# A change to a kernel

A Trainium2 kernel in Tile. Each change is traced through the code before it is run; then its result is given, and at the end why.

## The inputs

From the reference program:

~~~python
kernel_name = 'mk_sandwich_d1_jaxref_r4_2d3a0d'
~~~

The reference program's inputs, by name, type and shape:

~~~text
L0_attn_x: float32 [4, 1024, 512]
L0_attn_Wq: float32 [512, 512]
L0_attn_Wv: float32 [512, 512]
L0_attn_Wo: float32 [512, 512]
L0_attn_Wg: float32 [512, 512]
L0_attn_ln_gamma: float32 [512]
L0_attn_ln_beta: float32 [512]
L0_attn_beta: float32 [16]
L0_ffn_gate_w: float32 [512, 1536]
L0_ffn_up_w: float32 [512, 1536]
L0_ffn_down_w: float32 [1536, 512]
L0_ffn_gate_scale: float32 [1536]
L0_ffn_up_scale: float32 [1536]
L0_ffn_down_scale: float32 [512]
~~~

## The kernel

This version passes the check below. Parts that the changes do not touch are left out, as marked.

~~~python
import math
from contextlib import ExitStack
import concourse.bass as bass
import concourse.tile as tile
from concourse import mybir
from concourse.bass import ds, ts
from concourse.masks import make_identity
from concourse._compat import with_exitstack
F32 = mybir.dt.float32
I32 = mybir.dt.int32
F32R = mybir.dt.float32r
F8 = mybir.dt.float8e4
AF = mybir.ActivationFunctionType
ALU = mybir.AluOpType
P = 128
EPS = 1e-5
TINY = 2.0**-126
@with_exitstack
def sandwich(
    ctx: ExitStack,
    tc: tile.TileContext,
    x: bass.AP,
# ... lines 23 to 38 left out
):
    nc = tc.nc
    NT, D = x.shape
    I = gate_w.shape[1]
    NC = D // P
    NI = I // P
    TB = 512
    NS = TB // P
    NB = NT // TB
    Q = 32
    NQ = P // Q
    const = ctx.enter_context(tc.tile_pool(name="const", bufs=1))
    wpool = ctx.enter_context(tc.tile_pool(name="weights", bufs=1))
    xpool = ctx.enter_context(tc.tile_pool(name="x", bufs=2 * NS))
    big = ctx.enter_context(tc.tile_pool(name="big", bufs=1))
    work = ctx.enter_context(tc.tile_pool(name="work", bufs=2))
    small = ctx.enter_context(tc.tile_pool(name="small", bufs=3))
    dram = ctx.enter_context(tc.tile_pool(name="dram", bufs=2 * NS, space=bass.MemoryType.DRAM))
    ps_a = ctx.enter_context(tc.tile_pool(name="ps_a", bufs=1, space=bass.MemoryType.PSUM))
    ps_f = ctx.enter_context(tc.tile_pool(name="ps_f", bufs=2, space=bass.MemoryType.PSUM))
    ps_d = ctx.enter_context(tc.tile_pool(name="ps_d", bufs=1, space=bass.MemoryType.PSUM))
    class InOrder:
        def __init__(self, engine):
            self.engine = engine
        def __getattr__(self, name):
            op = getattr(self.engine, name)
            return lambda *args, **kwargs: tc.keep_in_program_order(op(*args, **kwargs))
# ... lines 66 to 68 left out
    def load_x(t, s, queues):
        xt = xpool.tile([P, D], F32, tag="x", name=f"x_{t}_{s}")
        w = D // len(queues)
        for h, queue in enumerate(queues):
            queue.dma_start(xt[:, ts(h, w)], x[ds(t * TB + s * P, P), ts(h, w)])
        return xt
    x_first = [load_x(0, s, [sp, act]) for s in range(NS)]
    def load_const(src, cols, name, queue=None):
        t = const.tile([P, cols], F32, tag=name, name=name)
        (queue or sp).dma_start(t, src)
        return t
    def load_square(src, name):
        w = wpool.tile([P, NC, D], F32, tag=name, name=name)
        v = src.rearrange("(c p) f -> p c f", p=P)
        for h in range(2):
            sp.dma_start(w[:, 2 * h : 2 * h + 2, :], v[:, 2 * h : 2 * h + 2, :])
        return w
# ... lines 86 to 88 left out
    gate_sb = wpool.tile([P, NC, I], F32R, tag="gate_sb", name="gate_sb")
    up_sb = wpool.tile([P, NC, I], F32R, tag="up_sb", name="up_sb")
    down_sb = wpool.tile([P, NI, D], F32R, tag="down_sb", name="down_sb")
# ... lines 92 to 94 left out
    PW = 2 * NC * P
# ... lines 96 to 102 left out
    ident = const.tile([P, P], F32, tag="ident", name="ident")
    make_identity(nc, ident)
    mean_r = const.tile([P, P], F32R, tag="mean_r", name="mean_r")
    mean_w = mean_r.bitcast(F32)
    dve.memset(mean_w, 1.0 / D)
    eps_sb = const.tile([P, 1], F32, tag="eps_sb", name="eps_sb")
    dve.memset(eps_sb, EPS)
    nhalf = const.tile([P, NS], F32, tag="nhalf", name="nhalf")
    dve.memset(nhalf, -0.5)
    carry = const.tile([P, NC], F32, tag="carry", name="carry")
    over = const.tile([P, len(pieces)], F32, tag="over", name="over")
    total = const.tile([P, 1], F32, tag="total", name="total")
    lam = const.tile([P, NC], F32, tag="lam", name="lam")
    act.activation(lam[:, 0:1], eps_sb, AF.Exp)
    def decay():
        act.activation(lam, beta_sb, AF.Exp, scale=-math.log(2.0))
        dve.tensor_scalar(lam, lam, -1.0, 1.0, ALU.mult, ALU.add)
        dve.tensor_scalar(lam, lam, TINY, 1.0, ALU.max, ALU.min)
    def scratch(n):
        t = big.tile([P, 4, PW], F32, tag=f"x1n{n}", name=f"scr_{n}")
        return [t[:, j, :] for j in range(4)]
# ... lines 124 to 131 left out
    def as_dst(z, n):
        return z.rearrange("p (a b) -> p a b", a=2 if n % 3 == 2 else NC)
    def load_piece(n):
        sp.dma_start(as_dst(parts[places[n]], n), pieces[n][1])
    def load_next(n):
        for m in range(n + 1, len(pieces)):
            if freed_by[m] == n:
                load_piece(m)
# ... lines 140 to 155 left out
    rounding = round_weights()
    def rounds(n):
        for _ in range(n):
            next(rounding, None)
    def pass_over():
# ... lines 161 to 164 left out
        column = dram.tile([P, 1], I32, tag="beyond", name="beyond", bufs=1)
        sp.dma_start(column, bits)
        yield
        row = work.tile([P, TB], I32, tag="ret", name="row")[0:1, :P]
# ... lines 169 to 174 left out
    def stats(src, mv):
        st = small.tile([P, 6], F32, tag="st", name="st")
        dve.bn_stats(st, src)
        dve.bn_aggr(mv, st)
    def rstd_in_place(var, n):
        pool.tensor_scalar(var, var, EPS, 1.0, ALU.add, ALU.mult)
        pool.tensor_tensor(var, var, nhalf[:, :n], ALU.pow)
    def moments(src):
        mv = small.tile([P, 2], F32, tag="mv", name="mv")
        stats(src, mv)
        rstd_in_place(mv[:, 1:2], 1)
        return mv
    def center_scale(dst, src, mv):
        dve.tensor_scalar(dst, src, mv[:, 0:1], mv[:, 1:2], ALU.subtract, ALU.mult)
    def shift_scale(dst, src, mv):
        nb = small.tile([P, 1], F32, tag="nb", name="nb", bufs=1)
        act.activation(nb, mv[:, 0:1], AF.Identity, scale=-1.0)
        act.activation(nb, nb, AF.Identity, scale=mv[:, 1:2])
        act.activation(dst, src, AF.Identity, bias=nb, scale=mv[:, 1:2])
    def in_turn(row):
        if len(row.shape) == 3:
            return row.rearrange("p (k g) j -> p g j k", k=2)
        return row.rearrange("p (k u) -> p u k", k=2)
    def as_read(bank, groups=False):
        if groups:
            return bank.rearrange("p (g j k) -> p g j k", j=Q, k=2)
        return bank.rearrange("p (u k) -> p u k", k=2)
    def in_order(bank):
        return bank.rearrange("p (u k) -> p k u", k=2)
    def project(po, w, col, parts, tokens=slice(None)):
        out = po.rearrange("p (g j) -> p g j", j=Q) if len(parts[0].shape) == 4 else po
        for c in range(NC):
            for h, part in enumerate(parts):
                to, row = out[:, tokens], part[:, c, tokens]
                if len(parts) > 1:
                    to, row = as_read(to), in_turn(row)
                pe.matmul(
                    to, w[:, c, ts(col, P)], row,
                    start=(c == 0 and h == 0), stop=(c == NC - 1 and h == len(parts) - 1),
                )
    homes = {"pa0": ps_a, "pa1": ps_a, "pf": ps_f, "pd0": ps_d, "pd1": ps_d, "pd2": ps_d, "pd3": ps_d}
    pa_turn = [1]
    def ps_tile(name, home="pa"):
        if home == "pa":
            pa_turn[0] = 1 - pa_turn[0]
            home = f"pa{pa_turn[0]}"
        elif home[:2] == "pa":
            pa_turn[0] = int(home[2])
        return homes[home].tile([P, TB], F32, tag=home, name=name)
    def turn(src, name, home="pa"):
        pt = ps_tile(name, home).rearrange("p (c j) -> p c j", c=NC)
        for c in range(NC):
            pe.transpose(pt[:, c, :], src[:, ts(c, P)], ident)
        return pt
    def turn_by_blocks(dst, src, tag, name):
        t = work.tile([P, NQ, NC, Q], F32, tag=tag, name=name)
        dve.transpose(t, src.rearrange("p (c a i) -> p a c i", c=NC, a=NQ))
        m = dram.tile([P, NQ, NC, Q], F32, tag="turn", name=f"m{name}", bufs=3)
        for b in range(NQ):
            sp.dma_start(
                m[:, b].rearrange("(a i) c j -> i a (c j)", a=NQ),
                t[ts(b, Q)].rearrange("i a c j -> i a (c j)"),
            )
        return lambda: sp.dma_start(dst, m)
    FAST = 2
    H = TB // 2
    LOW = 2.0**-12
    TOP_MASK = -4096
# ... lines 243 to 248 left out
    class Splitter:
        def __init__(self):
            self.inputs = {"v": wvT, "q": wqT, "g": wgT}
            self.raw = {}
            self.slots, self.slot_of, self.at_work = [], {}, {}
        def by_chunk(self, ap):
            return ap.rearrange("p (c f) -> p c f", c=NC)
        def new_room(self):
            room = work.tile([P, 2, D], F32, tag="xn", name="split_room", bufs=1)
            self.room = room[:, 0], room[:, 1]
        def new_slots(self):
            pairs = [
                big.tile([P, 2, TB], F32R, tag="fuse", name=f"slot_{n}", bufs=3) for n in range(2)
            ]
            pairs.append(down_sb[:, NI - 2 : NI, :])
            self.slots = [(self.by_chunk(pair[:, 0]), self.by_chunk(pair[:, 1])) for pair in pairs]
            for w in (gate_sb, up_sb):
                self.slots.append((w[:, :, I - 2 * P : I - P], w[:, :, I - P : I]))
        def copy(self, n):
            k, c = units[n]
            parts = operands.setdefault((k, c), {})
            parts["top"] = dram.tile([P, D], F32, tag=f"top_{k}{c}", name=f"dtop_{k}{c}", bufs=1)
            if k == "o":
                sp.dma_start(parts["top"], woT[ts(c, P), :])
            else:
                src = self.inputs[k].rearrange("(c p) f -> p c f", p=P)[:, :, ts(c, P)]
                sp.dma_start(self.by_chunk(parts["top"]), src)
        def load(self, k):
            w = wpool.tile([P, NC, D], F32R, tag=f"w{k}_sb", name=f"w{k}_units")
            for c in range(NC):
                sp.dma_start(w.bitcast(F32)[:, :, ts(c, P)], self.by_chunk(operands[k, c]["top"]))
            self.raw[k] = w
        def split(self, n):
            k, c = units[n]
            if k == "o" and c == 0:
                w, top, low = wo_sb[:, c], self.room[0], self.room[1]
                diff = top
            elif k == "o" and c == 1:
                w = wo_sb[:, c]
                top = work.tile([P, D], F32, tag="rstd", name=f"top_o{c}", bufs=1)
                low = work.tile([P, D], F32, tag="ret", name=f"low_o{c}")
                diff = top
            elif k == "o":
                w, top = wo_parts["top"].bitcast(F32)[:, c], self.room[n % 2]
                low, diff = wo_parts["low"][:, c], top
            else:
                w, top = self.raw[k].bitcast(F32)[:, :, ts(c, P)], self.by_chunk(self.room[n % 2])
                low, diff = self.slot_of[k, c] = self.slots[len(self.slot_of) % len(self.slots)]
            dve.tensor_scalar(top.bitcast(I32), w.bitcast(I32), TOP_MASK, None, ALU.bitwise_and)
            dve.tensor_tensor(low, w, top, ALU.subtract)
            m = low.bitcast(F32)
            dve.scalar_tensor_tensor(diff, top, -LOW, m, ALU.mult, ALU.add)
            act.activation(low, m, AF.Copy, scale=1.0 / LOW)
            self.at_work[n] = {"diff": diff} if k == "o" and c > 1 else {"diff": diff, "low": low}
        def store(self, n):
            k, c = units[n]
            for part, ap in self.at_work.pop(n).items():
                t = dram.tile([P, D], F32, tag=f"{part}_{k}{c}", name=f"d{part}_{k}{c}", bufs=1)
                operands.setdefault((k, c), {})[part] = t
                sp.dma_start(t if k == "o" else self.by_chunk(t), ap if k == "o" else ap.bitcast(F32))
        def part(self, k, c, part):
            if part == "top":
                return self.raw[k][:, :, ts(c, P)]
            return self.slot_of[k, c][("low", "diff").index(part)]
        def keep(self, n):
            k, c = units[n]
            if c == 0:
                room = big.tile([P, 2, NC, D], F32R, tag="x1n0", name="wo_parts")
                wo_parts["top"], wo_parts["low"] = room[:, 0], room[:, 1]
            for part in ("top", "low"):
                if part in operands[k, c]:
                    sp.dma_start(wo_parts[part].bitcast(F32)[:, c], operands[k, c][part])
        times = {
            (0, 1, "end"): "c12", (0, 2, "end"): "c13", (0, 3, "end"): "c14", (0, 4, "end"): "c15",
            (0, 6, "end"): "s12", (0, 7, "start"): "k12", (0, 7, "end"): "s13", (0, 8, "start"): "k13",
            (0, 11, "mid"): "w12 w13 w14 w15", (1, 0, "start"): "r s14", (1, 0, "mid"): "s15",
            (1, 0, "end"): "k14", (1, 1, "start"): "k15",
        }
        def at(self, *when):
            do = {"c": self.copy, "s": self.split, "k": self.store, "w": self.keep}
            for what in self.times.get(when, "").split():
                if what == "r":
                    self.new_room()
                else:
                    do[what[0]](int(what[1:]))
    RING = 4
    fetched, taken, done = [0], [0], [-RING]
    rings = []
    def fetch_weights(count=1):
        done[0] += count
        while fetched[0] < min(done[0] + RING, len(stream)):
            n = fetched[0]
            k, c, part = stream[n]
            if n == 0:
                rings.append(wpool.tile([P, RING, D], F32R, tag="wv_sb", name="w_ring"))
            sp.dma_start(rings[0].bitcast(F32)[:, n % RING], operands[k, c][part])
            fetched[0] += 1
    def next_unit(*what):
        n = taken[0]
        assert stream[n] == what, (stream[n], what)
        taken[0] += 1
        return rings[0][:, n % RING]
    gaps = {
        -2: [("begin", "v", 0)], -1: [("end", "v", 0), ("begin", "v", 1)],
        0: [("end", "v", 1)], 1: [("begin", "v", 2)], 2: [("end", "v", 2), ("begin", "v", 3)],
        3: [("end", "v", 3)], 4: [("begin", "q", 0)], 5: [("end", "q", 0), ("begin", "q", 1)],
        6: [("end", "q", 1)], 7: [("begin", "q", 2)], 8: [("end", "q", 2), ("begin", "q", 3)],
        9: [("end", "q", 3)], 10: [("begin", "g", 0)], 12: [("end", "g", 0)],
        13: [("begin", "g", 1)], 14: [("end", "g", 1)], 15: [("begin", "g", 2)],
        16: [("end", "g", 2)], 17: [("begin", "g", 3)], 18: [("end", "g", 3)],
    }
    o_gaps = [
# ... lines 361 to 363 left out
    class Retention:
        def new_mids(self):
            if self.mids is None:
                self.mids = wpool.tile([P, 4, 2, H], F32, tag="wg_sb", name=f"mids_{self.t}")
            return self.mids
        def __init__(self, t, xt=None):
            self.t = t
            self.xt = xt or [load_x(t, s, [sp]) for s in range(NS)]
            self.mv = small.tile([P, NS, 2], F32, tag="mv4", name=f"mv4_{t}", bufs=2)
            self.pv, self.pq, self.pg, self.ret, self.g = {}, {}, {}, {}, {}
            self.po, self.mvo, self.x1n, self.ptx, self.kept = {}, {}, {}, {}, {}
            self.center = shift_scale if t < 2 else center_scale
            self.fast = t >= FAST
            self.passes = t > 0
            self.bank, self.top, self.flipped = {}, {}, {}
            self.y_low, self.y_diff, self.mids, self.y_top = None, None, None, {}
            self.o_rests, self.pt = {}, {}
        def stats(self, s):
            stats(self.xt[s], self.mv[:, s, :])
        def rstd(self, s=None):
            if s is None:
                rstd_in_place(self.mv[:, :, 1], NS)
            else:
                rstd_in_place(self.mv[:, s, 1:2], 1)
        def load_again(self):
            self.xt = [load_x(self.t, s, [sp]) for s in range(NS)]
        def new_xnT(self):
            if self.passes and not self.fast:
                home = down_sb[:, NI // 2 : NI // 2 + NC, :]
                self.xnT = home.rearrange("p a (g c j) -> p (a g) c j", c=NC, j=Q)
                self.low, self.diff = (w[:, :, I // 2 : I // 2 + TB] for w in (gate_sb, up_sb))
            else:
                kind = F32R if self.fast else F32
                self.xnT = big.tile([P, TB // Q, NC, Q], kind, tag="xnT", name=f"xnT_{self.t}")
            self.by_chunk = self.xnT.rearrange("p g c j -> p c g j")
        def shift(self):
            mean, rstd = self.mv[:, :, 0], self.mv[:, :, 1]
            pool.tensor_scalar(mean, mean, -1.0, 1.0, ALU.mult, ALU.mult)
            pool.tensor_tensor(mean, mean, rstd, ALU.mult)
        def norm_x(self, s, shifted=False):
            if self.fast:
                mean, rstd = self.mv[:, s, 0:1], self.mv[:, s, 1:2]
                act.activation(self.xt[s], self.xt[s], AF.Identity, bias=mean, scale=rstd)
                self.x1n[s] = self.xt[s]
                return
            xn = work.tile([P, D], F32, tag="tok", name=f"xn_{self.t}_{s}", bufs=4)
            if shifted:
                mean, rstd = self.mv[:, s, 0:1], self.mv[:, s, 1:2]
                act.activation(xn, self.xt[s], AF.Identity, bias=mean, scale=rstd)
            else:
                center_scale(xn, self.xt[s], self.mv[:, s, :])
            self.x1n[s] = xn
        def turn_x(self, s, home="pa"):
            self.ptx[s] = turn(self.x1n.pop(s), f"ptx_{self.t}_{s}", home)
        def keep_x(self, s, copy=act.copy):
            copy(self.by_chunk[:, :, ts(s, NQ)], self.ptx.pop(s).rearrange("p c (b j) -> p c b j", j=Q))
        def cut_x(self, s):
            x = self.ptx.pop(s)
            self.top[s] = top = work.tile([P, NC, P], F32, tag="tok", name=f"top_{self.t}_{s}", bufs=4)
            dve.tensor_scalar(top.bitcast(I32), x.bitcast(I32), TOP_MASK, None, ALU.bitwise_and)
            act.copy(self.by_chunk[:, :, ts(s, NQ)], top.rearrange("p c (b j) -> p c b j", j=Q))
            dve.tensor_tensor(self.low[:, :, ts(s, P)], x, top, ALU.subtract)
        def part_x(self, s):
            low = self.low[:, :, ts(s, P)].bitcast(F32)
            dve.scalar_tensor_tensor(
                self.diff[:, :, ts(s, P)], low, -1.0 / LOW, self.top.pop(s), ALU.mult, ALU.add
            )
        def flip_x(self, s):
            if s == 0:
                self.m = dram.tile([TB, D], F32, tag="turn_x", name=f"mx_{self.t}", bufs=2)
            if s:
                sq = self.xt[s - 1]
            else:
                sq = work.tile([P, D], F32, tag="tok", name=f"xs_{self.t}_{s}", bufs=4)
            dve.transpose(
                sq.rearrange("p (a c j) -> p a c j", a=NQ, c=NC),
                self.x1n.pop(s).rearrange("p (c a i) -> p a c i", c=NC, a=NQ),
            )
            self.flipped[s] = sq
        def store_x(self, s):
            sp.dma_start(self.m[ts(s, P), :], self.flipped.pop(s))
        def send_x(self, s):
            self.flip_x(s)
            self.store_x(s)
        def fetch_x(self, s=None):
            xnT = self.xnT.bitcast(F32)
            tokens, groups = (slice(None), slice(None)) if s is None else (ts(s, 2 * P), ts(s, 2 * P // Q))
            for a in range(NQ):
                sp.dma_start(
                    xnT[ts(a, Q), groups].rearrange("p g c j -> p g (c j)"),
                    self.m[tokens, ts(a, P)].rearrange("(g i) f -> i g f", i=Q),
                )
        def quarter(self, part, k):
            n = TB // Q // NS
            if part is self.xnT:
                return self.by_chunk[:, :, ts(k, n)]
            return part[:, :, ts(k, P)].rearrange("p c (g j) -> p c g j", j=Q)
        def low_of(self, k):
            if k == 0:
                self.low = wpool.tile([P, NC, TB], F32R, tag="wo_sb" if self.t > FAST else "wq_sb", name=f"low_{self.t}")
            if self.t == FAST and k < 2:
                if k == 0:
                    self.tops = work.tile([P, 2, D], F32, tag="xn", name=f"tops_{self.t}", bufs=1)
                top = self.tops[:, k, :]
            elif self.t > FAST and k == NS - 1:
                top = work.tile([P, 2, D], F32, tag="xn", name=f"top_{self.t}_{k}", bufs=1)[:, 0, :]
            elif k == NS - 2:
                top = work.tile([P, D], F32, tag="rstd", name=f"top_{self.t}_{k}", bufs=1)
            else:
                top = work.tile([P, D], F32, tag="ret", name=f"top_{self.t}_{k}")
            self.top[k] = top = top.rearrange("p (c g j) -> p c g j", c=NC, j=Q)
            x = self.quarter(self.xnT, k)
            dve.tensor_scalar(top.bitcast(I32), x.bitcast(I32), TOP_MASK, None, ALU.bitwise_and)
            dve.tensor_tensor(self.quarter(self.low, k), x.bitcast(F32), top, ALU.subtract)
        def diff_of(self, k):
            if k == 0:
                self.diff = wpool.tile([P, NC, TB], F32R, tag="wq_sb" if self.t > FAST else "wo_sb", name=f"diff_{self.t}")
            low = self.quarter(self.low, k).bitcast(F32)
            dve.scalar_tensor_tensor(
                self.quarter(self.diff, k), low, -1.0 / LOW, self.top.pop(k), ALU.mult, ALU.add
            )
        def pass_of(self, bank, k, c, part):
# ... lines 486 to 497 left out
            if self.fast:
                fetch_weights()
        def begin(self, k, c, home):
            bank = self.bank[k, c] = ps_tile(f"p{k}{c}_{self.t}", home)
            self.pass_of(bank, k, c, "top")
            self.pass_of(bank, k, c, "low")
            act.activation(bank, bank, AF.Copy, scale=1.0 + LOW)
        def end(self, k, c):
            bank = self.bank.pop((k, c))
            self.pass_of(bank, k, c, "diff")
            bank = in_order(bank)
            if k == "v":
                if c == 0:
                    self.y = big.tile([P, NC, TB], F32, tag="y", name=f"y_{self.t}")
                start = 0.0 if (self.t * TB) % seq == 0 else carry[:, c : c + 1]
                for h in range(2):
                    y = self.y[:, c, ts(h, H)]
                    dve.tensor_tensor_scan(
                        y, lam[:, c : c + 1].to_broadcast([P, H]), bank[:, h], start,
                        ALU.mult, ALU.add,
                    )
                    start = y[:, H - 1 : H]
                dve.tensor_copy(carry[:, c : c + 1], self.y[:, c, TB - 1 : TB])
            elif k == "q":
                y = self.y
                yc = y[:, c, :].rearrange("p (h f) -> p h f", h=2)
                dve.tensor_tensor(yc, bank, yc, ALU.mult)
                if c == 0:
                    self.sum = work.tile([P, TB], F32, tag="rstd", name=f"ysum_{self.t}", bufs=1)
                elif c == 1:
                    pool.tensor_tensor(self.sum, y[:, 0, :], y[:, 1, :], ALU.add)
                else:
                    pool.tensor_tensor(self.sum, self.sum, y[:, c, :], ALU.add)
            else:
                act.activation(self.new_mids()[:, c], bank, AF.Silu)
        def gap(self, n):
            for what, k, c in gaps.get(n, ()):
                if what == "end":
                    self.end(k, c)
                else:
                    self.begin(k, c, f"pa{c % 2}")
        def mid(self, c):
            return self.new_mids()[:, c].rearrange("p h f -> p (h f)")
        def split_y(self, *chunks):
            if self.y_low is None:
                self.y_low = wpool.tile([P, NC, TB], F32R, tag="wq_sb", name=f"y_low_{self.t}")
            for c in chunks:
                dve.tensor_tensor(
                    self.y_low[:, c, :], self.y[:, c, :], self.y_top[c].bitcast(F32), ALU.subtract
                )
        def cut_y(self, *chunks):
            for c in chunks:
                self.y_top[c] = xpool.tile([P, TB], F32R, tag="x", name=f"y_top_{self.t}_{c}")
                top = work.tile([P, TB], F32, tag="ret", name=f"y_cut_{self.t}_{c}")
                y = self.y[:, c, :]
                dve.tensor_scalar(top.bitcast(I32), y.bitcast(I32), TOP_MASK, None, ALU.bitwise_and)
                act.copy(self.y_top[c], top)
        def rest_of_y(self):
            self.y_diff = big.tile([P, NC, TB], F32R, tag="y", name=f"y_diff_{self.t}")
            for c in range(NC):
                dve.scalar_tensor_tensor(
                    self.y_diff[:, c, :], self.y_low[:, c, :].bitcast(F32), -1.0 / LOW,
                    self.y_top[c].bitcast(F32), ALU.mult, ALU.add,
                )
        def o_gap(self, n):
            for part, s in o_gaps[n]:
                self.o_pass(part, s)
# ... lines 565 to 587 left out
        def v(self, c, home="pa", tokens=slice(None)):
            if c not in self.pv:
                self.pv[c] = ps_tile(f"pv_{self.t}_{c}", home)
            project(self.pv[c], wv_sb, c, [self.by_chunk], tokens)
        def scan(self, c):
            self.ret[c] = ret = work.tile([P, TB], F32, tag="ret", name=f"ret_{self.t}_{c}")
            first = (self.t * TB) % seq == 0
            dve.tensor_tensor_scan(
                ret,
                lam[:, c : c + 1].to_broadcast([P, TB]),
                self.pv.pop(c),
                0.0 if first else carry[:, c : c + 1],
                ALU.mult,
                ALU.add,
            )
            dve.tensor_copy(carry[:, c : c + 1], ret[:, TB - 1 : TB])
        def q(self, c, home="pa", tokens=slice(None)):
            if c not in self.pq:
                self.pq[c] = ps_tile(f"pq_{self.t}_{c}", home)
            project(self.pq[c], wq_sb, c, [self.by_chunk], tokens)
        def y_of(self, c):
            if c == 0:
                self.y = big.tile([P, NC, TB], F32, tag="y", name=f"y_{self.t}")
                self.sum = work.tile([P, TB], F32, tag="rstd", name=f"ysum_{self.t}", bufs=1)
            y = self.y
            dve.tensor_tensor(y[:, c, :], self.pq.pop(c), self.ret.pop(c), ALU.mult)
            if c == 1:
                pool.tensor_tensor(self.sum, y[:, 0, :], y[:, 1, :], ALU.add)
            elif c > 1:
                pool.tensor_tensor(self.sum, self.sum, y[:, c, :], ALU.add)
        def halves(self):
            self.hi, self.lo = (
                work.tile([P, TB], F32R, tag="ret", name=f"half_{self.t}") for _ in range(2)
            )
            act.copy(self.hi, self.sum)
            dve.tensor_tensor(self.lo, self.sum, self.hi, ALU.subtract)
        def average(self, dst):
            if self.t == 0:
                pe.matmul(dst, mean_w, self.sum, start=True, stop=True)
            else:
                pe.matmul(dst, mean_r, self.hi, start=True, stop=False)
                pe.matmul(dst, mean_r, self.lo, start=False, stop=True)
        def mean(self):
            self.mu = ps_tile(f"mu_{self.t}", "pa1" if self.fast else "pa")
            self.average(self.mu)
        def center_y(self):
            y = self.y
            self.sum = work.tile([P, TB], F32, tag="rstd", name=f"sqsum_{self.t}", bufs=1)
            for c in range(NC):
                dve.tensor_tensor(y[:, c, :], y[:, c, :], self.mu, ALU.subtract)
                if c == 0:
                    act.activation(self.sum, y[:, 0, :], AF.Square)
                else:
                    sq = work.tile([P, TB], F32, tag="ret", name=f"sq_{self.t}_{c}")
                    act.activation(sq, y[:, c, :], AF.Square)
                    pool.tensor_tensor(self.sum, self.sum, sq, ALU.add)
        def var(self):
            var = ps_tile(f"var_{self.t}", "pa0" if self.fast else "pa")
            self.average(var)
            by_block = "p (b j) -> p b j"
            turned = work.tile([P, TB], F32, tag="ret", name=f"var_{self.t}")
            turned = turned.rearrange(by_block, j=Q)
            dve.transpose(turned, var.rearrange(by_block, j=Q))
            self.column = work.tile([P, TB // Q], F32, tag="ret", name=f"roots_{self.t}")
            act.activation(self.column, turned[:, :, 0], AF.Sqrt, bias=eps_sb)
        def rstd_y(self):
            dve.reciprocal(self.column, self.column)
            self.sum = work.tile([P, TB], F32, tag="rstd", name=f"rstd_{self.t}", bufs=1)
            dve.transpose(
                self.sum.rearrange("p (b j) -> p b j", j=Q),
                self.column.unsqueeze(2).to_broadcast([P, TB // Q, Q]),
            )
        def gate(self, c, home="pa"):
            self.pg[c] = ps_tile(f"pg_{self.t}_{c}", home)
            project(self.pg[c], wg_sb, c, [self.by_chunk])
        def silu(self, c):
            home = big if c == 3 else work
            tag, bufs = ("fuse", 3) if home is big else ("sg", 3)
            self.g[c] = home.tile([P, TB], F32, tag=tag, name=f"g_{self.t}_{c}", bufs=bufs)
            act.activation(self.g[c], self.pg.pop(c), AF.Silu)
        def g_of(self, c, home="pa"):
            self.gate(c, home)
            self.silu(c)
        def scale_y(self, c):
            y = self.y
            dve.scalar_tensor_tensor(
                y[:, c, :], y[:, c, :], gamma_sb[:, c : c + 1], self.sum, ALU.mult, ALU.mult
            )
        def gate_y(self, c):
            y = self.y[:, c, :]
            if self.passes:
                g = self.mid(c)
            else:
                g = self.g.pop(c)
            dve.scalar_tensor_tensor(y, y, lnb_sb[:, c : c + 1], g, ALU.add, ALU.mult)
        def z(self, c):
            self.scale_y(c)
            self.gate_y(c)
        def o(self, s, home="pa"):
            self.po[s] = ps_tile(f"po_{self.t}_{s}", home)
            for c in range(NC):
                pe.matmul(
                    self.po[s], self.y[:, c, ts(s, P)], wo_sb[:, c, :],
                    start=(c == 0), stop=(c == NC - 1),
                )
        def o_moments(self, s):
            self.mvo[s] = moments(self.po[s])
        def x1_of(self, s):
            self.x1n[s] = work.tile([P, D], F32, tag="tok", name=f"x1n_{self.t}_{s}", bufs=4)
            center = shift_scale if self.fast else self.center
            to, po = self.x1n[s], self.po.pop(s)
            if self.fast:
                to, po = to.rearrange("p (k u) -> p k u", k=2), in_order(po)
            center(to, po, self.mvo[s])
            pool.tensor_tensor(self.xt[s], self.xt[s], self.x1n[s], ALU.add)
            self.kept[s] = dram.tile([P, D], F32, tag="kept", name=f"kept_{self.t}_{s}")
            sp.dma_start(self.kept[s], self.xt[s])
        def x1_moments(self, s):
            self.mvo[s] = moments(self.xt[s])
        def x1n_of(self, s, center=None):
            (center or self.center)(self.x1n[s], self.xt[s], self.mvo.pop(s))
        def new_x1nT(self):
            home = "x1n1" if self.t else "x1n0"
            self.x1nT = big.tile([P, 2, NC, TB], F32R, tag=home, name=f"x1nT_{self.t}")
        def turn_x1n(self, s, home="pa"):
            self.pt[s] = turn(self.x1n.pop(s), f"pt1_{self.t}_{s}", home)
        def move_x1n(self, s):
            x1n = self.x1n.pop(s)
            dst = x1n.rearrange("p (b c j) -> p b c j", b=NQ, c=NC)
            self.pt[s] = dst.rearrange("p b c j -> p c b j")
            return turn_by_blocks(dst, x1n, "ret", f"xs1_{self.t}_{s}")
        def part(self, h, s):
            part = self.x1nT[:, h, :, ts(s, P)]
            if len(self.pt[s].shape) == 4:
                part = part.rearrange("p c (b j) -> p c b j", j=Q)
            return part
        def upper_of(self, s):
            act.copy(self.part(0, s), self.pt[s])
        def rest_of(self, s):
            dve.tensor_tensor(self.part(1, s), self.pt[s], self.part(0, s), ALU.subtract)
            self.pt.pop(s)
    class Ffn:
        def __init__(self, a):
            self.t, self.kept = a.t, a.kept
            self.parts = [a.x1nT[:, 0], a.x1nT[:, 1]]
            self.f, self.g = {}, {}
            self.last = self.t == NB - 1
            self.lag = 4 if self.last else 2
            self.x1, self.d = [], [None] * NS
            if self.last:
                self.more = [
                    big.tile([P, 2, 2, TB], F32R, tag=tag, name=f"more_{tag}") for tag in ("xnT", "y")
                ]
        def gate(self, i):
            pg = ps_f.tile([P, TB], F32, tag="pf", name=f"pfg_{self.t}_{i}")
            project(pg, gate_sb, i, self.parts)
            self.g[i] = work.tile([P, TB], F32, tag="sg", name=f"gate_{self.t}_{i}", bufs=3)
            act.activation(self.g[i], pg, AF.Silu, scale=gs_sb[:, i : i + 1])
        def up(self, i):
            self.pu = ps_f.tile([P, TB], F32, tag="pf", name=f"pfu_{self.t}_{i}")
            project(self.pu, up_sb, i, self.parts)
        def fuse(self, i):
            g = self.g[i]
            dve.scalar_tensor_tensor(g, self.pu, us_sb[:, i : i + 1], g, ALU.mult, ALU.mult)
            k = i % 7
            if self.last and k > 2:
                f = self.more[(k - 3) // 2][:, (k - 3) % 2, :, :]
            else:
                f = big.tile([P, 2, TB], F32R, tag="fuse", name=f"fuse_{self.t}_{i}", bufs=3)
            act.copy(f[:, 0, :], g)
            self.f[i] = f
        def rest(self, i):
            f = self.f[i]
            dve.tensor_tensor(f[:, 1, :], self.g.pop(i), f[:, 0, :], ALU.subtract)
        def sums(self):
            self.pds = [ps_tile(f"pd_{self.t}_{s}", f"pd{s}") for s in range(NS)]
        def down(self, i, tokens=None):
            f = self.f[i]
            for s in range(NS) if tokens is None else tokens:
                for h in range(2):
                    pe.matmul(
                        as_read(self.pds[s]), in_order(f[:, h, :])[:, s // 2, ts(s % 2, P)],
                        down_sb[:, i, :].rearrange("p (k u) -> p u k", k=2),
                        start=(i == 0 and h == 0), stop=(i == NI - 1 and h == 1),
                    )
        def fetch(self, first=0, last=NS):
            for s in range(first, last):
                x1 = xpool.tile([P, D], F32, tag="x", name=f"x1_{self.t}_{s}")
                sp.dma_start(x1, self.kept[s])
                self.x1.append(x1)
        def scale(self, s):
            if s == 0:
                self.mv = small.tile([P, NS, 2], F32, tag="mv4", name=f"mvd_{self.t}", bufs=2)
            self.d[s] = work.tile([P, D], F32, tag="tok", name=f"d_{self.t}_{s}", bufs=4)
            halves = "p (k u) -> p k u"
            dve.tensor_tensor(
                self.d[s].rearrange(halves, k=2), in_order(self.pds[s]), ds_sb.rearrange(halves, k=2),
                ALU.mult,
            )
        def stats(self, s):
            stats(self.d[s], self.mv[:, s, :])
        def rstd(self, s=None):
            if s is None:
                rstd_in_place(self.mv[:, :, 1], NS)
            else:
                rstd_in_place(self.mv[:, s, 1:2], 1)
        def shift(self):
            mean, rstd = self.mv[:, :, 0], self.mv[:, :, 1]
            pool.tensor_scalar(mean, mean, -1.0, 1.0, ALU.mult, ALU.mult)
            pool.tensor_tensor(mean, mean, rstd, ALU.mult)
        def norm_shifted(self, s):
            mean, rstd = self.mv[:, s, 0:1], self.mv[:, s, 1:2]
            act.activation(self.d[s], self.d[s], AF.Identity, bias=mean, scale=rstd)
        def root(self, s):
            var = self.mv[:, s, 1:2]
            act.activation(var, var, AF.Sqrt, bias=eps_sb)
        def inverse(self, s):
            var = self.mv[:, s, 1:2]
            dve.reciprocal(var, var)
        def norm(self, s, center=center_scale):
            center(self.d[s], self.d[s], self.mv[:, s, :])
        def add(self, s, engine=pool):
            if engine is dve and s == NS - 1:
                return self.add_halves(s)
            engine.tensor_tensor(self.d[s], self.d[s], self.x1[s], ALU.add)
            self.store(s)
        def add_halves(self, s):
            for h, queue in enumerate((sp, act)):
                cols = ts(h, D // 2)
                dve.tensor_tensor(self.d[s][:, cols], self.d[s][:, cols], self.x1[s][:, cols], ALU.add)
                queue.dma_start(out[ds(self.t * TB + s * P, P), cols], self.d[s][:, cols])
        def store(self, s):
            sp.dma_start(out[ds(self.t * TB + s * P, P), :], self.d[s])
    def warm(n):
        for _ in range(n):
            pe.matmul(idle, mean_w, mean_w, start=True, stop=True)
    idle = ps_d.tile([P, P], F32, tag="pd0", name="idle")
    splitter = Splitter()
# ... lines 826 to 843 left out
    for s in range(NS):
        for later_s in {0: (1,), 2: (3,)}.get(s, ()):
            a.stats(later_s)
            a.rstd(later_s)
# ... lines 848 to 855 left out
        if s == 1:
            warm(2)
            a.v(0, "pf", early)
        if s == 3:
            a.v(1, "pf", early)
    decay()
    for n in range(4):
# ... lines 863 to 865 left out
    wo_sb = load_square(woT, "wo_sb")
    a.v(0, "pf", later)
    a.scan(0)
    a.v(1, "pf", later)
    a.scan(1)
    b.stats(0)
    a.q(0)
    a.y_of(0)
    b.stats(1)
    b.stats(2)
    a.q(1)
    a.y_of(1)
    b.stats(3)
    b.rstd()
    b.shift()
    splitter.split(8)
    for s in range(NS):
        b.norm_x(s, True)
    a.v(2, "pf")
    a.scan(2)
    splitter.split(9)
    splitter.store(8)
    a.q(2)
    a.y_of(2)
    splitter.split(10)
    splitter.store(9)
    b.new_xnT()
    b.turn_x(0, "pd0")
    b.turn_x(1, "pd1")
    a.v(3, "pf")
    a.scan(3)
    splitter.load("v")
    for n in range(2, 4):
        load_piece(n)
    for n in range(4, 8):
        splitter.copy(n)
    splitter.store(10)
    b.turn_x(2, "pd2")
    b.turn_x(3, "pd3")
    b.cut_x(0)
    a.q(3)
    splitter.load("q")
    for n in range(4, 7):
        load_piece(n)
    a.y_of(3)
    splitter.split(11)
    b.cut_x(1)
    a.g_of(0, "pf")
    a.mean()
    a.center_y()
    splitter.store(11)
    a.g_of(1, "pf")
    b.cut_x(2)
    b.cut_x(3)
    rounds(3)
    a.g_of(2, "pf")
    splitter.split(0)
    a.gate(3, "pf")
    a.silu(3)
    a.var()
    for s in range(NS):
        b.part_x(s)
    a.rstd_y()
    splitter.store(0)
    for c, home in enumerate(("pa0", "pf", "pf", "pa1")):
        b.begin("g", c, home)
    for c in range(NC):
        a.z(c)
    rounds(3)
    for c in range(NC):
        b.end("g", c)
    splitter.split(1)
    rounds(3)
    a.o(0, "pd0")
    splitter.split(2)
    splitter.store(1)
    a.o_moments(0)
    a.x1_of(0)
    rounds(2)
    a.o(1, "pd1")
    splitter.split(3)
    splitter.store(2)
    a.o_moments(1)
    a.x1_moments(0)
    a.x1_of(1)
    a.x1n_of(0)
    rounds(1)
    a.o(2, "pd2")
    rounds(3)
    splitter.split(4)
    a.o_moments(2)
    a.x1_moments(1)
    a.x1_of(2)
    a.x1n_of(1)
    splitter.store(3)
    a.o(3, "pd3")
    a.new_x1nT()
    b.begin("v", 0, "pf")
    a.turn_x1n(0)
    a.upper_of(0)
    a.o_moments(3)
    a.x1_moments(2)
    a.x1_of(3)
    a.x1n_of(2)
    a.rest_of(0)
    b.begin("v", 1, "pf")
    a.turn_x1n(1)
    a.upper_of(1)
    b.end("v", 0)
    splitter.split(5)
    splitter.store(4)
    b.begin("v", 2, "pd0")
    a.rest_of(1)
    b.end("v", 1)
    a.turn_x1n(2)
    a.upper_of(2)
    b.begin("v", 3, "pd1")
    a.x1_moments(3)
    a.x1n_of(3)
    a.rest_of(2)
    b.end("v", 2)
    splitter.split(6)
    splitter.store(5)
    b.begin("q", 0, "pd2")
    b.end("v", 3)
    b.begin("q", 1, "pd3")
    a.turn_x1n(3)
    a.upper_of(3)
    b.end("q", 0)
    splitter.split(7)
    splitter.store(6)
    a.rest_of(3)
    b.begin("q", 2, "pf")
    b.end("q", 1)
    b.begin("q", 3, "pf")
    b.end("q", 2)
    rounds(3)
    b.end("q", 3)
    splitter.store(7)
    rounds(3)
    l = None
    for t in range(NB):
        f, n = Ffn(a), None
        fast = b is not None and b.fast
        for i in range(NI):
            if t > 0 and (t > 1 or i) and not (fast and i == 11):
                (f if i else l).rest((i - 1) % NI)
            if t == 0 and i == 0:
                n = Retention(2)
            if t > 0 and b and i == 0 and t < NB - 2:
                n = Retention(t + 2)
            if l and not n and i == 0:
                l.fetch()
            if n and t and i == 1:
                n.stats(2)
                n.stats(3)
                n.rstd()
                n.shift()
            if l and i == 2:
                for s in range(NS if b else NS // 2):
                    l.scale(s)
            if l and not b and i == 3:
                for s in range(NS // 2, NS):
                    l.scale(s)
            if l and not b and i in (6, 7):
                for s in range(2 * i - 12, 2 * i - 10):
                    l.norm(s)
                    l.add(s)
            if fast and i == 3:
                l.stats(3)
                l.rstd()
                l.shift()
            if t == 0 and i == 4:
                b.z(0)
            if t == 0 and 7 <= i < 10:
                b.x1_moments(i - 7)
            f.gate(i)
            if t == 0 and i in (5, 6):
                n.norm_x(2 * i - 10, True)
                n.norm_x(2 * i - 9, True)
            if fast and i < 7:
                b.gap(3 * i)
            if fast and 7 <= i < 10:
                b.o_gap(3 * i - 21)
            if t == 0 and i == 7:
                n.fetch_x()
            splitter.at(t, i, "start")
            if n and t and i == 2:
                n.store_x(2)
                n.store_x(3)
            if n and t and i == 7:
                n.fetch_x(1)
            if fast and i == 8:
                b.o_moments(0)
                b.o_moments(1)
                b.x1_of(0)
                b.x1_of(1)
            if n and t and i == 8:
                n.low_of(0)
                n.low_of(1)
            if fast and i == 2:
                l.stats(0)
            if fast and i == 6:
                b.gate_y(3)
                b.cut_y(3)
            if t == 0 and i == 1:
                b.halves()
            if t == 0 and i == 3:
                b.var()
            if t == 0 and i == 4:
                b.z(1)
            if t == 0 and i == 5:
                b.z(2)
                b.z(3)
            if t == 0 and 6 <= i < 10:
                b.o(i - 6)
            if t == 0 and i == 8:
                b.new_x1nT()
            if t == 0 and 7 <= i < 10:
                b.x1n_of(i - 7)
            if t == 0 and 7 <= i < 9:
                b.move_x1n(i - 7)()
            if t == 0 and 8 <= i < 10:
                b.upper_of(i - 8)
            if t == 0 and 6 <= i < 9:
                b.o_moments(i - 6)
            if fast and i == 9:
                b.x1_moments(0)
                b.x1_moments(1)
                b.x1n_of(0, shift_scale)
                b.x1n_of(1, shift_scale)
                if n:
                    n.diff_of(0)
                    n.diff_of(1)
            if fast and i == 10:
                b.x1_of(2)
                b.x1_of(3)
            f.up(i)
            if n and i == 11:
                n.gap(-2)
            if fast and i == 11:
                b.new_x1nT()
            f.fuse(i)
            if t == 0 and i == 1:
                b.mean()
                b.center_y()
            if t == 0 and i == 2:
                b.halves()
            if t == 0 and i == 9:
                load = b.move_x1n(2)
                load()
                b.o_moments(3)
            if t == 0 and i == 10:
                b.x1_moments(3)
            if b and i == (11 if t else 10):
                b.x1n_of(3, center_scale)
            if fast and i == 11:
                f.rest(10)
            if t == 0 and i == 10:
                b.upper_of(2)
            if fast and i == 9:
                b.o_moments(2)
                loads = [b.move_x1n(s) for s in range(2)]
            if fast and i == 11:
                for s in range(2):
                    b.upper_of(s)
                    b.rest_of(s)
            if t == 0 and i == 3:
                b.rstd_y()
            if fast and i == 4:
                b.halves()
            if fast and i < 6:
                b.gap(3 * i + 1)
# ... lines 1139 to 1145 left out
            if fast and i == 3:
                b.halves()
                l.norm_shifted(0)
                l.norm_shifted(1)
# ... lines 1150 to 1160 left out
            if fast and i == 7:
                b.rest_of_y()
            splitter.at(t, i, "mid")
            if t == NB - 1 and 1 < i < 5:
                next(passing, None)
            if n and t and i == 2:
                l.fetch(0, 2)
            if fast and 7 <= i < 10:
                b.o_gap(3 * i - 20)
            if fast and i == 9:
                for load in loads:
                    load()
                b.o_moments(3)
            if n and t and i == 8:
                n.low_of(2)
                n.low_of(3)
            if t == 0 and i == 10:
                n.diff_of(0)
                n.diff_of(1)
            if fast and i == 10:
                b.x1_moments(2)
                b.x1_moments(3)
                b.x1n_of(2)
                if n:
                    n.diff_of(2)
                    n.diff_of(3)
            if t == 0:
                rounds(3 if 0 < i < 6 else 6 if i < 8 else 0)
                if i < 11:
                    f.rest(i)
                if 0 < i < 5:
                    n.stats(i - 1)
                if i == 4:
                    n.rstd()
                    n.shift()
                if i == 8:
                    n.low_of(0)
                    n.low_of(1)
                if i in (9, 10):
                    n.low_of(i - 7)
            if l and not b and i in (4, 5):
                l.stats(2 * i - 8)
                l.stats(2 * i - 7)
                if i == 5:
                    l.rstd()
            if n and i == 6:
                n.new_xnT()
            if t == 0 and 6 <= i < 10:
                b.x1_of(i - 6)
            if t == 0 and 8 <= i < 11:
                b.rest_of(i - 8)
            if n and t > 0 and i in (6, 7):
                if i == 6:
                    n.fetch_x(0)
            if fast and i == 6:
                b.load_again()
            if t == 0 and i in (5, 6):
                n.send_x(2 * i - 10)
                n.send_x(2 * i - 9)
            if t == 0 and i == 10:
                n.diff_of(2)
                n.diff_of(3)
            if t == 0 and i == 8:
                fetch_weights(RING)
            if i == f.lag:
                f.sums()
# ... lines 1227 to 1238 left out
            if n and i == 11:
                if t:
                    b.turn_x1n(2, "pf")
                    b.upper_of(2)
                    b.rest_of(2)
                b.turn_x1n(3, "pf")
                b.upper_of(3)
                b.rest_of(3)
# ... lines 1247 to 1255 left out
            if fast and i == 4:
                b.var()
                b.gap(14)
                b.rstd_y()
# ... lines 1260 to 1264 left out
            if n and i == 11:
                n.gap(-1)
                if t == 0:
                    f.rest(11)
            splitter.at(t, i, "end")
            if n and t and i == 0:
                n.stats(0)
# ... lines 1272 to 1303 left out
def round_exactly(ctx: ExitStack, tc: tile.TileContext, kept, weights, names):
    nc = tc.nc
    const = ctx.enter_context(tc.tile_pool(name="units", bufs=1))
    neg_low = const.tile([P, 1], F32, tag="neg_low", name="neg_low")
    nc.vector.memset(neg_low, -(2.0**-6))
    low_unit = const.tile([P, 1], F32, tag="low_unit", name="low_unit")
    nc.vector.memset(low_unit, 1.5 * 2.0**14)
    rounded = []
    with tc.tile_pool(name="pieces", bufs=3) as pool:
        for src, name in zip(weights, names):
            dst = kept.tile(list(src.shape), F32, tag=name, name=name)
            for r in range(src.shape[0] // P):
                w = pool.tile([P, src.shape[1]], F32, tag="w", name=f"{name}_w_{r}")
                c = pool.tile([P, src.shape[1]], F32, tag="c", name=f"{name}_c_{r}")
# ... lines 1318 to 1332 left out
def retention_ffn_sandwich(ctx: ExitStack, tc: tile.TileContext, *args):
    nc = tc.nc
    out, seq = args[-2:]
    kept = ctx.enter_context(tc.tile_pool(name="flag", bufs=1, space=bass.MemoryType.DRAM))
    flag = kept.tile([1, 1], I32, tag="flag", name="flag")
    sandwich(tc, *args, flag=flag)
    beyond = nc.values_load(flag, min_val=0, max_val=0x7F800000)
    with tc.If(beyond != 0):
        with tc.tile_pool(name="rounded", bufs=1, space=bass.MemoryType.DRAM) as kept_rounded:
            weights = round_exactly(tc, kept_rounded, args[8:11], ("gate_w8", "up_w8", "down_w8"))
            sandwich(tc, *args[:8], *weights, *args[11:])
def kernel(**inputs):
# ... lines 1345 to 1347 left out
    def given(name):
        return _np.asarray(inputs[name])
    def by_partition(a):
        return a.reshape(-1, P).T
    x = given("L0_attn_x")
    B, L, D = x.shape
# ... lines 1354 to 1372 left out
    for name, a in laid.items():
        a = _np.ascontiguousarray(a)
        arrays[f"in_{name}"] = a
        args.append(nc.dram_tensor(f"in_{name}", a.shape, mybir.dt.from_np(a.dtype), kind="ExternalInput").ap())
    out = nc.dram_tensor("out_0", (B * L, D), F32, kind="ExternalOutput").ap()
# ... lines 1378 to 1382 left out
~~~

## The check

Each version is built for the chip and then run in the instruction-level simulator with its race detector on. The run must end, and the outputs must be finite and agree with the reference within bounds. A version can fail by a data race, a semaphore race, a deadlock, NaN or inf, wrong values, a read of memory that it has not written, or a refusal by the build. The simulator fills memory that was never written with NaN and refuses most reads of bytes that still belong to an earlier tile. Tile gives a tile its slot at its first write; tiles of one tag take their slots in the order in which the code first writes them, while other ready work may be reordered; a deadlock over slots is found when the kernel is built.

## Change 1, to the kernel above

~~~diff
--- before.py
+++ after.py
@@ -320,7 +320,7 @@
                     sp.dma_start(wo_parts[part].bitcast(F32)[:, c], operands[k, c][part])
         times = {
             (0, 1, "end"): "c12", (0, 2, "end"): "c13", (0, 3, "end"): "c14", (0, 4, "end"): "c15",
-            (0, 6, "end"): "s12", (0, 7, "start"): "k12", (0, 7, "end"): "s13", (0, 8, "start"): "k13",
+            (0, 6, "mid"): "s12", (0, 7, "start"): "k12", (0, 7, "fill"): "s13", (0, 8, "start"): "k13",
             (0, 11, "mid"): "w12 w13 w14 w15", (1, 0, "start"): "r s14", (1, 0, "mid"): "s15",
             (1, 0, "end"): "k14", (1, 1, "start"): "k15",
         }
@@ -894,6 +894,7 @@
     b.turn_x(1, "pd1")
     a.v(3, "pf")
     a.scan(3)
+    rounds(3)
     splitter.load("v")
     for n in range(2, 4):
         load_piece(n)
@@ -925,6 +926,7 @@
     a.var()
     for s in range(NS):
         b.part_x(s)
+    rounds(3)
     a.rstd_y()
     splitter.store(0)
     for c, home in enumerate(("pa0", "pf", "pf", "pa1")):
@@ -961,6 +963,7 @@
     a.o(3, "pd3")
     a.new_x1nT()
     b.begin("v", 0, "pf")
+    b.begin("v", 1, "pf")
     a.turn_x1n(0)
     a.upper_of(0)
     a.o_moments(3)
@@ -968,10 +971,9 @@
     a.x1_of(3)
     a.x1n_of(2)
     a.rest_of(0)
-    b.begin("v", 1, "pf")
+    b.end("v", 0)
     a.turn_x1n(1)
     a.upper_of(1)
-    b.end("v", 0)
     splitter.split(5)
     splitter.store(4)
     b.begin("v", 2, "pd0")
@@ -997,9 +999,10 @@
     a.rest_of(3)
     b.begin("q", 2, "pf")
     b.end("q", 1)
+    rounds(1)
     b.begin("q", 3, "pf")
     b.end("q", 2)
-    rounds(3)
+    rounds(2)
     b.end("q", 3)
     splitter.store(7)
     rounds(3)
@@ -1039,7 +1042,15 @@
                 b.z(0)
             if t == 0 and 7 <= i < 10:
                 b.x1_moments(i - 7)
+            if t == 0 and 7 <= i < 10:
+                splitter.at(t, i, "fill")
+                for k in {8: (0, 1), 9: (2,)}.get(i, ()):
+                    n.low_of(k)
             f.gate(i)
+            if t == 0 and i == 1:
+                b.halves()
+            if t == 0 and 0 < i < 8:
+                rounds(2)
             if t == 0 and i in (5, 6):
                 n.norm_x(2 * i - 10, True)
                 n.norm_x(2 * i - 9, True)
@@ -1068,10 +1079,6 @@
             if fast and i == 6:
                 b.gate_y(3)
                 b.cut_y(3)
-            if t == 0 and i == 1:
-                b.halves()
-            if t == 0 and i == 3:
-                b.var()
             if t == 0 and i == 4:
                 b.z(1)
             if t == 0 and i == 5:
@@ -1109,6 +1116,10 @@
             if t == 0 and i == 1:
                 b.mean()
                 b.center_y()
+            if t == 0 and i == 3:
+                b.var()
+            if t == 0 and i == 10:
+                n.low_of(3)
             if t == 0 and i == 2:
                 b.halves()
             if t == 0 and i == 9:
@@ -1185,7 +1196,7 @@
                     n.diff_of(2)
                     n.diff_of(3)
             if t == 0:
-                rounds(3 if 0 < i < 6 else 6 if i < 8 else 0)
+                rounds({0: 4, 7: 3}.get(i, 1 if i < 7 else 0))
                 if i < 11:
                     f.rest(i)
                 if 0 < i < 5:
@@ -1193,11 +1204,6 @@
                 if i == 4:
                     n.rstd()
                     n.shift()
-                if i == 8:
-                    n.low_of(0)
-                    n.low_of(1)
-                if i in (9, 10):
-                    n.low_of(i - 7)
             if l and not b and i in (4, 5):
                 l.stats(2 * i - 8)
                 l.stats(2 * i - 7)
~~~

### Trace

1. The hunks in order, with what each touches.
- `times`: `s12` moves from `(0, 6, "end")` to `(0, 6, "mid")`. `s13` moves to a new key `(0, 7, "fill")`. Touches tag "xn" (the room), tags "rstd" and "ret", and `wo_sb`.
- `rounds(3)` after `a.scan(3)` and `rounds(3)` before `a.rstd_y()`: rounding of gate/up/down weights, scratch tags x1n0/x1n1.
- `b.begin("v", 1, "pf")` moves above `a.turn_x1n(0)`, and `b.end("v", 0)` moves above `a.turn_x1n(1)`. Touches the two pf banks, pa, and tag "y".
- `rounds(3)` becomes `rounds(1)` plus `rounds(2)` around `begin("q", 3)`/`end("q", 2)`.
- Loop top: `splitter.at(t, i, "fill")`, with `low_of(0)`, `low_of(1)` at i=8 and `low_of(2)` at i=9, before `f.gate(i)`.
- After `f.gate(i)`: `b.halves()` at i=1, and `rounds(2)` for i=1..7.
- `b.var()` at i=3 moves behind `f.fuse(3)`; `low_of(3)` at i=10 goes behind `f.fuse(10)`.
- The later `rounds` count changes, and the old `low_of` calls are removed.

2. Rounds total. `PW = 2 * NC * P` = 1024 with NC=4. The loop and its i=11 tail give NI=12, so I=1536. Each matrix is 6144 elements per partition, or 6 pieces, and three matrices make 18. `n % 3 == 2` marks the down pieces. The old printed calls before the loop add to 3+3+3+2+1+3+3+3 = 21. The old loop gives 6 at i=0, 15 over i=1..5 and 12 over i=6,7, which is 33, so the total is 54, or three steps per piece. The new preloop is 27. The new loop gives 4 at i=0, 14 from `rounds(2)`, 6 over i=1..6 and 3 at i=7, which is 27, so the total is again 54. No weight is left unrounded.

3. Is any weight read before its rounding? Cumulative counts at the end of i=0, 1, 5, 6, 7 are old 27, 30, 42, 48, 54 and new 31, 34, 46, 49, 54. The new count is never behind. `f.gate(6)` needs piece 9, that is 30 steps, and 46 are done by the end of i=5. `f.gate(10)` needs 48 and has 54.

4. Does running ahead overwrite live data? Pieces 9 and above write gate/up columns from 768 on and down rows from 6 on. There live `self.low, self.diff` at `I // 2 : I // 2 + TB` = 768:1280, `b.xnT` in down rows 6..9, and the slots in columns 1280:1536 and rows 10..11. Preloop rounds now reach 27, pieces 0..8: columns below 768 and rows 0..5. Piece 9 starts in i=0, after `b.end("q", 3)` and `splitter.store(7)`. No live operand is overwritten in program order, and Tile orders the engines on that.

5. Are pieces loaded before they are rounded? By the first new `rounds(3)` only piece 0 is consumed; `load_piece` for 2, 3 and 4..6 are printed later, so 0 and 1 are loaded in unprinted lines. Piece 1 is used after `cut_x(3)`, and piece 2 before `a.rstd_y()`, behind the `range(2, 4)` loads. Pieces 3..6 follow the `range(4, 7)` loads. Later pieces come from `load_next`, whose loop starts at `n + 1`. `round_weights` is left out, so its inner tiles cannot be traced.

6. Scratch x1n0: `a.new_x1nT()` takes that tag over. Old code had 15 steps before it, pieces 0..4; new code has 21, pieces 0..6. Pieces from 5 on were rounded after the takeover in the passing code, so their places are fixed outside x1n0; moving them earlier adds no access behind the takeover. x1n1 is taken by `b.new_x1nT()` at i=8, and rounding still ends at i=7.

7. PSUM pf, two buffers. The earlier pf tiles (`a.gate`, `b.begin("g")`) are all consumed before `a.o(0)`. `begin("v", 0)` and `begin("v", 1)` take both banks. `turn_x1n(0)` defaults to pa, and `end("v", 0)` comes without any third pf request. The next pf request is `begin("q", 2, "pf")`, after the ends of v0 and v1. The pa sequence is unchanged.

8. Operands of the moved `begin("v", 1)`: unit 1 is split by `splitter.split(1)` well before. Slot numbers follow split order 8..11, 0..7 modulo 5: v0 gets 4, v1 gets 0, q1 gets 4. `splitter.split(5)` rewrites slot 4 only after `b.end("v", 0)`. The "y" tile made in `end("v", 0)` displaces a's y, last read in `a.o(3)`, which is earlier.

9. `halves` at i=1 still precedes `mean` after `f.fuse(1)`. The i=2 `halves` precedes `var` at i=3, and `rstd_y` at i=3 stands further down than the new `var`. `var` asks for pa and two "ret" tiles; hi and lo are released by its own `average`, whose matmuls precede `turned`. No cycle there.

10. Does `split(13)` stall on its tags? "rstd" (one buffer) held `rstd_1`, last read by `b.z(3)` at i=5. The old "ret" order was xs1_0, low_o1, xs1_1, xs1_2, top_3. The new order is low_o1 (i=7 fill), xs1_0 (i=7), xs1_1 (i=8), xs1_2 (i=9), top_3 (i=10). With two buffers xs1_1 takes the slot of low_o1 or of xs1_0, and low_o1's last reader is `store(13)` at `(0, 8, "start")`. That call stands above `b.move_x1n(i - 7)()` in the same trip, so the release is earlier in program order. xs1_2's slot is freed by stores of i=8 or before; top_3 waits on xs1_1's.

11. `low_of(0)` at i=8 takes "xn" (one buffer) for `tops`, displacing the split room. Its last readers are `split(12)` at i=6 and `store(12)` at `(0, 7, "start")`. `split(13)` uses no room. `tops` is last read by `diff_of(1)` at i=10, before the `r` of `(1, 0, "start")`. Its "wq_sb" tile displaces the q units, last read in `b.begin("q", 3, "pf")`.

12. `low_of(2)` at i=9 takes "rstd" from `top_o1`, read last by `store(13)` at i=8. All `low_of` calls read `xnT`, filled by `n.fetch_x()` at i=7. `low_of(3)` after `f.fuse(10)` precedes `diff_of(3)`. `diff_of(0)` takes "wo_sb" at i=10; `b.o(3)` at i=9 and both splits are behind it.

13. Data visibility: the moved vector instructions keep declared tile operands, so Tile adds the waits. The Trainium skill's Vector engine page says queue order alone does not make a same-engine read-after-write safe; the tracked dependencies cover that. No new operand kind or engine appears.

14. Weighing: no printed line shows a fault. The riskiest access is the earlier "ret" tile of `split(13)`, released by `store(13)` at `(0, 8, "start")` ahead of `move_x1n(1)`. What remains is the unprinted rounding generator under its new step placement. The forecast is a pass.

Verdict before the run: it passes the check (chance of passing: 86 in 100).

### Result

The version passed the check. It also gave the right result on a Trainium2 chip.

## Why change 1 passed

A near version read memory that it had not written, or went out of bounds:

~~~text
RuntimeError: Attempt to read data for sbuf tensor over_122 (id: 21) accessed memory that's partially uninitialized
~~~

From that version to this one:

~~~diff
--- before.py
+++ after.py
@@ -1000,6 +1000,8 @@
     b.begin("q", 2, "pf")
     b.end("q", 1)
+    rounds(1)
     b.begin("q", 3, "pf")
     b.end("q", 2)
+    rounds(2)
     b.end("q", 3)
     splitter.store(7)
~~~

The easiest break was the count of calls to the rounding generator, which the change spreads anew. The rule comes from the code: `rounds(n)` only advances `rounding` by n `next` calls, so work with no call left for it is never emitted.

Printed calls before this change: 21 ahead of the loop and 33 in it, 54. After it: 27 ahead (two new `rounds(3)`, and `rounds(1)` plus `rounds(2)` in place of one `rounds(3)`) and 27 in the loop (4, then 14 from `rounds(2)`, 6 over i=1..6, 3 at i=7), again 54. At three steps for each of 18 pieces, a reading that the left-out generator does not print, that reaches the end.

The near version lacks exactly `rounds(1)` and `rounds(2)` around `b.begin("q", 3, "pf")`, so it makes 51 calls: 17 pieces on that reading. `over` is `const.tile([P, len(pieces)], ...)`, one column per piece. The message calls `over_122` "partially uninitialized", which fits one missing column; the reader is likely in `pass_over`, which is left out. The two lines restore those three steps. The near version's effect on a chip: not run.

The trace in hindsight. The forecast was right. Step 2 decided it: old 21+33 and new 27+27 both recount to 54, and the near version's 51 shows what a shortfall does. The step spoke of weights and did not mention that `over` depends on the same calls. Step 3's running counts (27, 30, 42, 48, 54 against 31, 34, 46, 49, 54) also recount correctly. Steps 2 to 6 rested partly on left-out lines: three steps per piece, the piece layout, and where pieces and scratch lie. Step 14 ranked the "ret" tile as riskiest, yet kept the unprinted generator as the remaining doubt; the passing run settles both for this version.

To carry over. When a change redistributes the calls that advance a generator emitting kernel work, total them before and after, and check each tile that gets one column per piece against that total.
